# Start-up rework of the hand-synchronised Flamingo kernel: order of key transposes, token and weight loads, query transposes, weight signs and inverse roots

A Trainium2 kernel in raw Bass, reviewed for correctness before it was run.

## The reference

~~~python
import numpy as np
import jax
import jax.numpy as jnp
def _softmax(x, axis=-1):
    return jax.nn.softmax(x, axis=axis)
def _gelu(x):
    return jax.nn.gelu(x, approximate=True)
def _silu(x):
    return jax.nn.silu(x)
def _sigmoid(x):
    return jax.nn.sigmoid(x)
def _layernorm(x, axis=-1, eps=1e-05):
    m = jnp.mean(x, axis=axis, keepdims=True)
    v = jnp.var(x, axis=axis, keepdims=True)
    return (x - m) / jnp.sqrt(v + eps)
def _scatter_add(tgt, idx, src, axis=0):
    return tgt.at[idx].add(src)
def _segment_sum(src, seg, n):
    return jax.ops.segment_sum(src, seg, n)
kernel_name = 'mk_flamingo_gated_d1_seqx_r8_f2a7e4'
def setup_inputs(seed: int=0):
    np.random.seed(seed)
    _w = jnp.asarray
    def _rec_inputs():
        import jax
        import jax.numpy as jnp
        _rk = jax.random.key(seed)
        x = 7.22e-05 + 1 * jax.random.normal(jax.random.fold_in(_rk, 1), (16, 128, 256), jnp.float32)
        _lenS = 128 - jax.random.randint(jax.random.fold_in(_rk, 7), (16,), 0, max(1, 128 // 4) + 1, jnp.int32)
        _lenS2 = 128 - jax.random.randint(jax.random.fold_in(_rk, 8), (16,), 0, max(1, 128 // 4) + 1, jnp.int32)
        _ctx_512P = jax.random.normal(jax.random.fold_in(_rk, 11), (16, 16, 64), jnp.float32)
        _ctx_512c = jax.random.dirichlet(jax.random.fold_in(_rk, 511), 0.3 * jnp.ones((16,), jnp.float32), (16, 128))
        _ctx_512t = jnp.einsum('bsk,bkd->bsd', _ctx_512c, _ctx_512P)
        _ctx_512t = _ctx_512t * jax.lax.rsqrt(jnp.mean(jnp.square(_ctx_512t)) + 1e-12) * 0.953939
        ctx_512 = -0.000514642 + 1.00011 * (_ctx_512t + 0.3 * jax.random.normal(jax.random.fold_in(_rk, 611), (16, 128, 64), jnp.float32))
        _g = jax.random.normal(jax.random.fold_in(_rk, 9001), (2, 1), jnp.float32)
        _g = jnp.sign(_g) * jnp.maximum(jnp.abs(_g), 1.0) + (_g == 0) * 1.0
        g_xattn = _g[0]
        g_ffn = _g[1]
        return (x, ctx_512, g_xattn, g_ffn)
    x, ctx_512, g_xattn, g_ffn = _rec_inputs()
    def _L0_xattn_setup():
        import jax, jax.numpy as jnp
        import numpy as np
        B, S, E = (2, 256, 256)
        QH, KVH = (32, 8)
        D = E // QH
        G = QH // KVH
        DROPOUT = 1.0
        key = jax.random.key(seed)
        k1, k2, k3 = jax.random.split(key, 3)
        q = jax.random.normal(k1, (B, S, E), dtype=jnp.float32)
        k = jax.random.normal(k2, (B, S, E // G), dtype=jnp.float32)
        v = jax.random.normal(k3, (B, S, E // G), dtype=jnp.float32)
        return {'q': q, 'k': k, 'v': v}
    _L0_xattn_all = _L0_xattn_setup()
    _L0_xattn_in = {k: v for k, v in _L0_xattn_all.items() if k in ()}
    del _L0_xattn_all
    def _L0_ffn_setup():
        import jax, jax.numpy as jnp
        import numpy as np
        @jax.custom_vjp
        def ste_sign(x):
            return jnp.sign(x)
        def _ste_fwd(x):
            return (jnp.sign(x), None)
        def _ste_bwd(_, g):
            return (g,)
        ste_sign.defvjp(_ste_fwd, _ste_bwd)
        D_MODEL = 256
        D_HIDDEN = 1024
        key = jax.random.key(seed)
        k_x, k_up, k_dn = jax.random.split(key, 3)
        x = jax.random.normal(k_x, (2, 256, D_MODEL), dtype=jnp.float32)
        up_weight = jax.random.normal(k_up, (D_HIDDEN, D_MODEL), dtype=jnp.float32) * 0.02
        down_weight = jax.random.normal(k_dn, (D_MODEL, D_HIDDEN), dtype=jnp.float32) * 0.02
        up_scale = jnp.ones((D_HIDDEN,), dtype=jnp.float32)
        down_scale = jnp.ones((D_MODEL,), dtype=jnp.float32)
        output_scale = jnp.ones((1,), dtype=jnp.float32)
        return {'x': x, 'up_weight': up_weight, 'down_weight': down_weight, 'up_scale': up_scale, 'down_scale': down_scale, 'output_scale': output_scale}
    _L0_ffn_all = _L0_ffn_setup()
    _L0_ffn_in = {k: v for k, v in _L0_ffn_all.items() if k in ('up_weight', 'down_weight', 'up_scale', 'down_scale', 'output_scale')}
    del _L0_ffn_all
    return {'x': x, 'ctx_512': ctx_512, 'g_xattn': g_xattn, 'g_ffn': g_ffn, 'L0_ffn_up_weight': _L0_ffn_in['up_weight'], 'L0_ffn_down_weight': _L0_ffn_in['down_weight'], 'L0_ffn_up_scale': _L0_ffn_in['up_scale'], 'L0_ffn_down_scale': _L0_ffn_in['down_scale'], 'L0_ffn_output_scale': _L0_ffn_in['output_scale']}
def reference(x, ctx_512, g_xattn, g_ffn, L0_ffn_up_weight, L0_ffn_down_weight, L0_ffn_up_scale, L0_ffn_down_scale, L0_ffn_output_scale):
    import jax
    import jax.numpy as jnp
    def _L0_xattn_ref(q, k, v):
        import jax, jax.numpy as jnp
        import numpy as np
        B, S, E = (2, 256, 256)
        QH, KVH = (32, 8)
        D = E // QH
        G = QH // KVH
        DROPOUT = 1.0
        b, s, _ = q.shape
        qh = q.reshape(b, s, KVH, G, D).transpose(0, 2, 3, 1, 4)
        kh = k.reshape(b, s, KVH, D).transpose(0, 2, 1, 3)
        vh = v.reshape(b, s, KVH, D).transpose(0, 2, 1, 3)
        scale = 1.0 / jnp.sqrt(jnp.float32(D))
        scores = jnp.einsum('bkgsd,bktd->bkgst', qh, kh) * scale
        attn = jax.nn.softmax(scores, axis=-1) / DROPOUT
        out = jnp.einsum('bkgst,bktd->bkgsd', attn, vh)
        return out.transpose(0, 3, 1, 2, 4).reshape(b, s, E)
    def _L0_ffn_ref(x, up_weight, down_weight, up_scale, down_scale, output_scale):
        import jax, jax.numpy as jnp
        import numpy as np
        @jax.custom_vjp
        def ste_sign(x):
            return jnp.sign(x)
        def _ste_fwd(x):
            return (jnp.sign(x), None)
        def _ste_bwd(_, g):
            return (g,)
        ste_sign.defvjp(_ste_fwd, _ste_bwd)
        D_MODEL = 256
        D_HIDDEN = 1024
        up_w = ste_sign(up_weight)
        down_w = ste_sign(down_weight)
        hidden = jnp.einsum('bsd,hd->bsh', x, up_w) * up_scale
        hidden = jax.nn.relu(hidden)
        out = jnp.einsum('bsh,dh->bsd', hidden, down_w) * down_scale
        return out * output_scale
    x = x + jnp.tanh(g_xattn[0]) * _L0_xattn_ref(_layernorm(x, axis=-1), ctx_512, ctx_512)
    x = x + jnp.tanh(g_ffn[0]) * _L0_ffn_ref(_layernorm(x, axis=-1), L0_ffn_up_weight, L0_ffn_down_weight, L0_ffn_up_scale, L0_ffn_down_scale, L0_ffn_output_scale)
    return x
_drawn_inputs = setup_inputs
def setup_inputs(seed=0):
    import zlib
    import numpy as np
    out = dict(_drawn_inputs(seed))
    spreads = {'L0_ffn_up_scale': (1.0, 0.2), 'L0_ffn_down_scale': (1.0, 0.2)}
    factors = {}
    for name, (base, spread) in spreads.items():
        noise = np.random.default_rng([zlib.crc32(name.encode()), seed]).standard_normal(out[name].shape)
        drawn = base * np.exp(spread * noise) if base else spread * noise
        out[name] = jnp.asarray(drawn.astype(out[name].dtype))
    for name, factor in factors.items():
        out[name] = (out[name] * factor).astype(out[name].dtype)
    return out
~~~

## The kernel before

This version passed the check below.

Parts that the change does not touch are left out, as marked.

~~~python
import concourse.bass as bass
from concourse import mybir
from contextlib import ExitStack
def flamingo_kernel(nc: bass.Bass, x, ctx_in, g_xattn, g_ffn, up_w, down_w, up_s, down_s, out_s, out):
    fp32, bf16, fp16 = mybir.dt.float32, mybir.dt.bfloat16, mybir.dt.float16
    ALU, ACT, AX = mybir.AluOpType, mybir.ActivationFunctionType, mybir.AxisListType
    B, S, E = x.shape
    KF = ctx_in.shape[2]
    D = 8
    KVH = KF // D
    QH = E // D
    G = QH // KVH
    JP = KVH // 2
    HID = up_w.shape[0]
    HK = HID // 128
    FC = E // 128
    GB = 4
    NG = B // GB
    EPS = 1e-5
    SCALE = float(D) ** -0.5
    SHIFT = float(2 ** 20)
    UP_TARGET = 64.0
    ONE = 3 * D
    NC = KVH
    PIPE = 4
    es = ExitStack()
    with es:
        def sb(name, shape, dt):
            return es.enter_context(nc.sbuf_tensor(name, shape, dt))
        def pb(name, shape, dt):
            return es.enter_context(nc.psum_tensor(name, shape, dt))
        def sem(name):
            return es.enter_context(nc.semaphore(name))
        X = sb("X", [128, B, E], fp32)
        CTX = sb("CTX", [128, B, KF], fp32)
        KP = sb("KP", [128, B * KVH, 2, 32], bf16)
        KR = sb("KR", [128, B * KVH, D], fp32)
        KTA = sb("KTA", [128, B, JP * 128], bf16)
        KTS = [sb(f"KTS{i}", [128, JP, 128], bf16) for i in range(2)]
        KTT = [sb(f"KTT{i}", [128, JP, 128], bf16) for i in range(2)]
        VA = sb("VA", [128, B, KVH * 32], fp32)
        V = [sb(f"V{i}", [128, KVH, 32], fp32) for i in range(2)]
        Q = sb("Q", [128, QH, D], fp32)
        QS = sb("QS", [128, QH, 2, 32], fp16)
        QT = [sb(f"QT{i}", [128, JP, G * 128], fp16) for i in range(4)]
        NM = [sb(f"NM{i}", [128, 2, 2, 2, G], fp32) for i in range(2)]
        MP = sb("MP", [128, 2, 2, 2, G], fp16)
        MT = [sb(f"MT{i}", [32, 128], fp16) for i in range(2)]
        P = [sb(f"P{i}", [128, KVH, G * 128], fp32) for i in range(2)]
        OS = [sb(f"OS{i}", [128, G * 128], fp32) for i in range(2)]
        RC = [sb(f"RC{i}", [128, G, 4], fp32) for i in range(2)]
        AO = [sb(f"AO{i}", [128, 2, 4, G, D], fp32) for i in range(2)]
# ... lines 53 to 57 left out
        HALF = sb("HALF", [128, B], fp32)
        IDF = sb("IDF", [128, 128], fp32)
        IDH = sb("IDH", [128, 128], fp16)
        GX = sb("GX", [128, 1], fp32)
        TX = sb("TX", [128, 1], fp32)
        GF = sb("GF", [128, 1], fp32)
        TF = sb("TF", [128, 1], fp32)
        OSC = sb("OSC", [128, 1], fp32)
        DS = sb("DS", [128, E], fp32)
        CS = sb("CS", [128, E], fp32)
        US = sb("US", [128, HK], fp32)
        UN = sb("UN", [128, HK], fp32)
# ... lines 70 to 74 left out
        UW = sb("UW", [128, HK, E], fp32)
        DW = sb("DW", [128, FC, HID], fp32)
        SU = sb("SU", [128, HK, E], fp16)
        SD = sb("SD", [128, FC, HID], fp16)
        UT = sb("UT", [128, HK * FC, 128], fp16)
        DT = sb("DT", [128, FC, HK, 128], fp16)
        WF = [w[:, :, :].rearrange("p a b -> p (a b)") for w in (UW, DW)]
        WS = [w[:, :, :].rearrange("p a b -> p (a b)") for w in (SU, SD)]
        ST2 = sb("ST2", [128, GB, 6], fp32)
        MV2 = sb("MV2", [128, GB, 2], fp32)
        VE2 = sb("VE2", [128, GB], fp32)
        RS2 = sb("RS2", [128, GB], fp32)
        XN = sb("XN", [128, GB, E], fp32)
        XH = sb("XH", [128, 2, GB, E], fp16)
        XT = sb("XT", [128, 2, FC, GB * 128], fp16)
        HF = [sb(f"HF{i}", [128, 512], fp32) for i in range(2)]
        HP = [sb(f"HP{i}", [128, 2, 512], fp16) for i in range(4)]
        YS = sb("YS", [128, GB, E], fp32)
        PS_ = [pb(f"PS{i}", [128, 512], fp32) for i in range(2)]
        PT_ = [pb(f"PT{i}", [128, 512], fp32) for i in range(2)]
        PQ = pb("PQ", [128, 512], fp32)
        PM = pb("PM", [128, 512], fp32)
        PO = pb("PO", [128, 512], fp32)
        PX = pb("PX", [128, 512], fp32)
        PQh, PMh = PQ[:, :].bitcast(fp16), PM[:, :].bitcast(fp16)
        UPB = [PS_[0], PS_[1], PM]
        YB = [PT_[0], PT_[1], PO, PX]
        ld_ctx = [sem(f"ld_ctx{i}") for i in range(2)]
        ld_x = [sem(f"ld_x{i}") for i in range(NG)]
        ld_small = sem("ld_small")
        ld_g = sem("ld_g")
        ld_w = [sem(f"ld_w{i}") for i in range(2)]
        ident = sem("ident")
        zeroed = sem("zeroed")
        k_hi, k_r1, k_mid0, k_mid, k_lo, k_twice = (
            sem(n) for n in ("k_hi", "k_r1", "k_mid0", "k_mid", "k_lo", "k_twice"))
        v_ready = sem("v_ready")
        kt_ld = [sem(f"kt_ld{i}") for i in range(NG)]
        st_ready, mv_ready, ve_ready, rs_ready, nb_ready = (
            sem(n) for n in ("st_ready", "mv_ready", "ve_ready", "rs_ready", "nb_ready"))
        tx_ready = sem("tx_ready")
        q_ready, hi_ready, lo_ready = sem("q_ready"), sem("hi_ready"), sem("lo_ready")
        qt_ld = [sem(f"qt_ld{i}") for i in range(2)]
        kts_ld = [sem(f"kts_ld{i}") for i in range(2)]
        ktt_ld = [sem(f"ktt_ld{i}") for i in range(2)]
        v_ld = [sem(f"v_ld{i}") for i in range(2)]
        s_done, max_done = sem("s_done"), sem("max_done")
        mh_ready, mp_ready, mtr_done, mt_ready = sem("mh_ready"), sem("mp_ready"), sem("mtr_done"), sem("mt_ready")
        m_ld = [sem(f"m_ld{i}") for i in range(2)]
        t_done, exp_done = sem("t_done"), sem("exp_done")
        pv_done, os_ready, otr_done = sem("pv_done"), sem("os_ready"), sem("otr_done")
        rc_ready, ao_ready, x1_ready = sem("rc_ready"), sem("ao_ready"), sem("x1_ready")
        sign_done, wt_ld = sem("sign_done"), [sem(f"wt_ld{i}") for i in range(2)]
        um_ready, uma_ready, us_step, un_ready, cs_ready = (
            sem(n) for n in ("um_ready", "uma_ready", "us_step", "un_ready", "cs_ready"))
        st2_ready, mv2_ready, ve2_ready, rs2_ready, xn_ready, xh_ready, xl_ready = (
            sem(n) for n in ("st2_ready", "mv2_ready", "ve2_ready", "rs2_ready", "xn_ready", "xh_ready", "xl_ready"))
        xtr_done, xt_ready = sem("xtr_done"), sem("xt_ready")
        up_done, hf_ready, hh_ready, hl_ready, down_done, y_done = (
            sem(n) for n in ("up_done", "hf_ready", "hh_ready", "hl_ready", "down_done", "y_done"))
        ys_ready, y_ready, stored = sem("ys_ready"), sem("y_ready"), sem("stored")
        block = es.enter_context(nc.Block())
        HEAD, TAIL = (-2, -1, 0, 1), (B - 2, B - 1, B)
        LOOP = (2, B - 2)
        def steps(engine, step):
            for t in HEAD:
                step(t, t % PIPE, t)
            with engine.Fori(0, (LOOP[1] - LOOP[0]) // PIPE) as i:
                for u in range(PIPE):
                    step(i * PIPE + LOOP[0] + u, (LOOP[0] + u) % PIPE, None)
            for t in TAIL:
                step(t, t % PIPE, t)
        STAT = (slice(0, 1), slice(1, GB)) + tuple(slice(n * GB, n * GB + GB) for n in range(1, NG))
        KROWS = (slice(0, GB * KVH), slice(GB * KVH, B * KVH))
        def has(t, d):
            return t is None or 0 <= t + d < B
        def turn(t, par, d):
            odd = (par + d) % 2
            return (t + d - odd) // 2 + 1 if isinstance(t, int) else (t + (d - odd)) // 2 + 1
        @block.sync
        def _(sp):
            def load_context(i):
                bs = (slice(0, GB), slice(GB, B))[i]
                sp.dma_start(CTX[:, bs, :], ctx_in[bs, :, :].rearrange("b s f -> s b f")).then_inc(ld_ctx[i], 16)
            def load_tokens(n):
                sp.dma_start(X[:, n * GB:(n + 1) * GB, :],
                             x[n * GB:(n + 1) * GB, :, :].rearrange("b s f -> s b f")).then_inc(ld_x[n], 16)
            load_context(0)
            load_tokens(0)
            load_context(1)
            load_tokens(1)
            def later_loads():
                sp.dma_start(UW[:, :, :], up_w.rearrange("(k p) f -> p k f", p=128)).then_inc(ld_w[0], 16)
                for n in range(2, NG):
                    load_tokens(n)
                sp.dma_start(DW[:, :, :], down_w.rearrange("(c p) h -> p c h", p=128)).then_inc(ld_w[1], 16)
            def keys(n):
                sp.wait_ge(k_twice, 1 if n == 0 else 2)
                bs = slice(n * GB, (n + 1) * GB)
                sp.dma_start_transpose(
                    KTA[:, bs, :].rearrange("p b (j t) -> p (b j) t", j=JP),
                    KP[:, n * GB * KVH:(n + 1) * GB * KVH, :, :].rearrange("p j o c -> p (j o c)")).then_inc(kt_ld[n], 16)
            def queries(b, r, place):
                sp.dma_start_transpose(
                    QT[place][:, 2 * r:2 * r + 2, :].rearrange("p j (g t) -> p (j g) t", g=G),
                    QS[:, QH // 2 * r:QH // 2 * (r + 1), :, :].rearrange("p h c r -> p (h c r)")).then_inc(qt_ld[r], 16)
            def signs(n):
                sp.wait_ge(sign_done, 4 * (n + 1))
                dst = UT[:, :, :] if n == 0 else DT[:, :, :, :].rearrange("p c k n -> p (c k) n")
                sp.dma_start_transpose(dst, WS[n]).then_inc(wt_ld[n], 16)
            def shift_rows(b, hf, place):
                sp.dma_start(QT[place][ONE:128:32, 2 * hf:2 * hf + 2, :], MT[hf][:, :]).then_inc(m_ld[hf], 16)
            def step(t, place, tt):
                par, nxt = place % 2, 1 - place % 2
                if has(tt, 2):
                    if tt is None or tt >= 0:
                        sp.wait_ge(s_done, NC * (t + 1))
                    if tt == -2:
                        keys(0)
                        sp.wait_ge(kt_ld[0], 16)
                    sp.dma_start(KTS[par][:, :, :], KTA[:, bass.ds(t + 2, 1), :].rearrange(
                        "p o (j t) -> p (o j) t", j=JP)).then_inc(kts_ld[par], 16)
                if has(tt, 1):
                    if tt is None or tt >= 1:
                        sp.wait_ge(t_done, NC * t)
                    sp.dma_start(KTT[nxt][:, :, :], KTA[:, bass.ds(t + 1, 1), :].rearrange(
                        "p o (j t) -> p (o j) t", j=JP)).then_inc(ktt_ld[nxt], 16)
                if has(tt, 0):
                    sp.wait_ge(mt_ready, 2 * t + 2)
                    shift_rows(t, 1, place)
                if has(tt, 1):
                    if tt == -1:
                        sp.wait_ge(v_ready, 3)
                    if has(tt, 2):
                        sp.wait_ge(lo_ready, 2 * (t + 2) + 1)
                    if tt is None or tt >= 1:
                        sp.wait_ge(pv_done, 2 * t)
                    sp.dma_start(V[nxt][:, :, :], VA[:, bass.ds(t + 1, 1), :].rearrange(
                        "p o (j c) -> p (o j) c", j=KVH)).then_inc(v_ld[nxt], 16)
                if has(tt, 2):
                    if tt == -2:
                        sp.wait_ge(lo_ready, 1)
                    queries(t + 2, 0, (place + 2) % 4)
                    sp.wait_ge(lo_ready, 2 * (t + 2) + 2)
                if has(tt, 1):
                    sp.wait_ge(mt_ready, 2 * (t + 1) + 1)
                    shift_rows(t + 1, 0, (place + 1) % 4)
                if has(tt, 2):
                    queries(t + 2, 1, (place + 2) % 4)
                if tt == -2:
                    later_loads()
                if tt == -1:
                    for n in range(1, NG):
                        keys(n)
                    signs(0)
                if tt == HEAD[-1]:
                    signs(1)
                    for n in range(1, NG):
                        sp.wait_ge(kt_ld[n], 16)
            steps(sp, step)
            for n in range(NG):
                for i in range(GB):
                    sp.wait_ge(y_ready, n * GB + i + 1)
                    sp.dma_start(out[n * GB + i, :, :], X[:, n * GB + i, :]).then_inc(stored, 16)
            sp.wait_ge(stored, 16 * B)
        @block.gpsimd
        def _(pool):
            nc.gpsimd.memset(IDF[:, :], 0.0).then_inc(zeroed, 1)
            pool.wait_ge(zeroed, 1)
            nc.gpsimd.affine_select(out=IDF[:, :], in_=IDF[:, :], compare_op=ALU.not_equal, fill=1.0, base=0,
                                    pattern=[[-1, 128]], channel_multiplier=1).then_inc(ident, 1)
            nc.gpsimd.memset(HALF[:, :], -0.5).then_inc(x1_ready, 1)
            va = VA[:, :, :].rearrange("p b (j c) -> p (b j) c", c=32)
            nc.gpsimd.memset(va[:, :, D:D + 1], 1.0).then_inc(v_ready, 1)
            nc.gpsimd.memset(va[:, :, D + 1:32], 0.0).then_inc(v_ready, 1)
            def inverse_roots(n):
                pool.wait_ge(x1_ready, 1)
                pool.wait_ge(ve_ready, n + 1)
                nc.gpsimd.tensor_tensor(RS1[:, STAT[n]], VE1[:, STAT[n]], HALF[:, STAT[n]],
                                        ALU.pow).then_inc(rs_ready, 1)
            def step(t, place, tt):
                par = place % 2
                if tt == -2:
                    inverse_roots(0)
                    inverse_roots(1)
                if has(tt, 2):
                    for r in range(2):
                        hs = slice(QH // 2 * r, QH // 2 * (r + 1))
                        pool.wait_ge(hi_ready, 2 * (t + 2) + r + 1)
                        nc.gpsimd.tensor_tensor(
                            QS[:, hs, 1, 0:ONE].rearrange("p h (r d) -> p h r d", d=D),
                            Q[:, hs, :].rearrange("p h (o d) -> p h o d", o=1).to_broadcast([128, QH // 2, 3, D]),
                            QS[:, hs, 0, 0:ONE].rearrange("p h (r d) -> p h r d", d=D),
                            ALU.subtract).then_inc(lo_ready, 1)
                if tt in (-1, 0, 1):
                    inverse_roots(tt + 3)
                if tt == B - 2:
                    pool.wait_ge(ve2_ready, 1)
                    nc.gpsimd.tensor_tensor(RS2[:, :], VE2[:, :], HALF[:, 0:GB], ALU.pow).then_inc(rs2_ready, 1)
                if has(tt, -1):
                    pool.wait_ge(ao_ready, 2 * t)
                    xb = X[:, bass.ds(t - 1, 1), :].rearrange("p o f -> p (o f)")
                    nc.gpsimd.tensor_tensor(xb, xb, AO[1 - par][:, :, :, :, :].rearrange("p h c g d -> p (h c g d)"),
                                            ALU.add).then_inc(x1_ready, 1)
                if tt == 0:
                    pool.wait_ge(um_ready, 1)
                    nc.gpsimd.partition_all_reduce(uma[:, :], um[:, :], 128,
                                                   bass.bass_isa.ReduceOp.max).then_inc(uma_ready, 1)
            steps(pool, step)
            with pool.Fori(0, NG - 1) as n:
                pool.wait_ge(ve2_ready, n + 2)
                nc.gpsimd.tensor_tensor(RS2[:, :], VE2[:, :], HALF[:, 0:GB], ALU.pow).then_inc(rs2_ready, 1)
        @block.scalar
        def _(act):
            act.dma_start(GX[:, :], g_xattn[None, :].to_broadcast([128, 1])).then_inc(ld_g, 16)
            act.dma_start(GF[:, :], g_ffn[None, :].to_broadcast([128, 1])).then_inc(ld_g, 16)
            act.dma_start(OSC[:, :], out_s[None, :].to_broadcast([128, 1])).then_inc(ld_small, 16)
            act.dma_start(DS[:, :], down_s[None, :].to_broadcast([128, E])).then_inc(ld_small, 16)
            act.dma_start(US[:, :], up_s.rearrange("(k p) -> p k", p=128),
                          allow_slow_non_contiguous=True).then_inc(ld_small, 16)
            def middle():
                act.wait_ge(k_r1, 2)
                nc.scalar.copy(KP[:, KROWS[1], 0, D:2 * D], KR[:, KROWS[1], :]).then_inc(k_mid, 1)
            def values():
                act.wait_ge(ld_ctx[0], 16)
                act.wait_ge(ld_ctx[1], 16)
                act.wait_ge(tx_ready, 1)
                nc.scalar.mul(VA[:, :, :].rearrange("p b (j c) -> p (b j) c", c=32)[:, :, 0:D],
                              CTX[:, :, :].rearrange("p b (j d) -> p (b j) d", d=D), TX[:, 0:1]).then_inc(v_ready, 1)
            def sign(n, quarter):
                act.wait_ge(ld_w[n], 16)
                w = slice(quarter * HK * E // 4, (quarter + 1) * HK * E // 4)
                nc.scalar.activation(WS[n][:, w], WF[n][:, w], ACT.Sign).then_inc(sign_done, 1)
            act.wait_ge(ld_g, 32)
            nc.scalar.activation(TX[:, :], GX[:, :], ACT.Tanh).then_inc(tx_ready, 1)
            nc.scalar.activation(TF[:, :], GF[:, :], ACT.Tanh).then_inc(tx_ready, 1)
            def hidden(n, k, first, more):
                act.wait_ge(up_done, n * HK + k + 1)
                if k >= 2 or not first:
                    act.wait_ge(hl_ready, n * HK + k - 1)
                nc.scalar.activation(HF[k % 2][:, :], UPB[k % 3][:, :], ACT.Relu,
                                     scale=UN[:, k:k + 1]).then_inc(hf_ready, 1)
                if k >= 4:
                    act.wait_ge(down_done, n * (HK - 1) + k - 3)
                elif k == 3 and not first:
                    act.wait_ge(y_done, n * GB)
                elif not first:
                    act.wait_ge(down_done, n * (HK - 1) + k - 2)
                nc.scalar.activation(HP[k % 4][:, 0, :], UPB[k % 3][:, :], ACT.Relu,
                                     scale=UN[:, k:k + 1]).then_inc(hh_ready, 1)
                if k == 4 and more:
                    act.wait_ge(xn_ready, n + 2)
                    act.wait_ge(xtr_done, 2 * n + 2)
                    nc.scalar.copy(XH[:, 0, :, :], XN[:, :, :]).then_inc(xh_ready, 1)
            def layer_norm(b):
                for side in range(2):
                    nc.scalar.activation(
                        Q[:, :, :].rearrange("p (j g s) d -> p j g s d", j=JP, s=2)[:, :, :, side, :],
                        X[:, bass.ds(b, 1), :].rearrange(
                            "p o (j s g d) -> p (o j) s g d", j=JP, s=2, d=D)[:, :, side, :, :],
                        ACT.Identity, bias=NB1[:, bass.ds(b, 1)],
                        scale=RS1[:, bass.ds(b, 1)]).then_inc(q_ready, 1)
            def step(t, place, tt):
                par = place % 2
                if has(tt, 2):
                    if tt in HEAD:
                        act.wait_ge(nb_ready, 1 if tt == -2 else 2)
                    if tt is None or tt >= -1:
                        act.wait_ge(lo_ready, 2 * (t + 2))
                    layer_norm(t + 2)
                for c in range(NC):
                    if has(tt, 0):
                        act.wait_ge(t_done, NC * t + c + 1)
                        if tt is None or tt >= 2:
                            if c % 4 == 0:
                                act.wait_ge(pv_done, 2 * (t - 2) + c // 4 + 1)
                        nc.scalar.activation(P[par][:, c, :], PT_[c % 2][:, :], ACT.Exp,
                                             scale=SCALE).then_inc(exp_done, 1)
                    if c == 0 and has(tt, 2):
                        act.wait_ge(q_ready, 2 * (t + 3))
                        for r in range(2):
                            if tt != -2:
                                act.wait_ge(qt_ld[r], 16 * (t + 2))
                            hs = slice(QH // 2 * r, QH // 2 * (r + 1))
                            nc.scalar.copy(QS[:, hs, 0, 0:ONE].rearrange("p h (r d) -> p h r d", d=D),
                                           Q[:, hs, :].rearrange("p h (o d) -> p h o d", o=1).to_broadcast(
                                               [128, QH // 2, 3, D])).then_inc(hi_ready, 1)
                    if tt == -2:
                        if c == 1:
                            middle()
                            values()
                    if tt == -1 and c in (1, 3):
                        sign(0, c - 1)
                        sign(0, c)
                    if c == 2 and has(tt, -1):
                        act.wait_ge(pv_done, 2 * t)
                        if tt != 1:
                            act.wait_ge(otr_done, 2 * t - 2)
                        nc.scalar.copy(OS[1][:, :], PO[:, :]).then_inc(os_ready, 1)
                    if tt in (0, 1) and c in (1, 4):
                        sign(1, 2 * tt + c // 4)
                    if tt == B - 1:
                        if c < 2:
                            act.wait_ge(xn_ready, 1)
                            high = nc.scalar.copy(XH[:, 0, 2 * c:2 * c + 2, :], XN[:, 2 * c:2 * c + 2, :])
                            if c == 1:
                                high.then_inc(xh_ready, 1)
                        if c == 7:
                            act.wait_ge(un_ready, 1)
                            hidden(0, 0, True, True)
                    if tt == B and c == 2:
                        hidden(0, 1, True, True)
                    if c == 5 and has(tt, 0):
                        act.wait_ge(pv_done, 2 * t + 1)
                        if tt is None or tt >= 1:
                            act.wait_ge(otr_done, 2 * t - 1)
                        nc.scalar.copy(OS[0][:, :], PO[:, :]).then_inc(os_ready, 1)
                if tt == HEAD[-1]:
                    act.wait_ge(nb_ready, len(STAT))
            steps(act, step)
            for k in range(2, HK):
                hidden(0, k, True, True)
            with act.Fori(1, NG - 1) as n:
                for k in range(HK):
                    hidden(n, k, False, True)
            for k in range(HK):
                hidden(NG - 1, k, False, False)
        @block.vector
        def _(dve):
            CX = CTX[:, :, :].rearrange("p b (j d) -> p (b j) d", d=D)
            nc.vector.memset(KP[:, :, 0, ONE + 1:32], 0.0)
            nc.vector.memset(KP[:, :, 0, ONE:ONE + 1], SHIFT)
            nc.vector.memset(QS[:, :, :, ONE:32], 0.0)
            dve.wait_ge(ident, 1)
            nc.vector.tensor_copy(IDH[:, :], IDF[:, :]).then_inc(ident, 1)
            def high_rest(i):
                ks = KROWS[i]
                dve.wait_ge(ld_ctx[i], 16)
                nc.vector.tensor_copy(KP[:, ks, 0, 0:D], CX[:, ks, :]).then_inc(k_hi, 1)
                if i:
                    offsets(0)
                dve.wait_ge(k_hi, i + 1)
                nc.vector.tensor_tensor(KR[:, ks, :], CX[:, ks, :], KP[:, ks, 0, 0:D], ALU.subtract).then_inc(k_r1, 1)
            def low_twice(i):
                ks = KROWS[i]
                if i:
                    dve.wait_ge(k_mid, 1)
                else:
                    dve.wait_ge(k_r1, 1)
                    nc.vector.tensor_copy(KP[:, ks, 0, D:2 * D], KR[:, ks, :]).then_inc(k_mid0, 1)
                    dve.wait_ge(k_mid0, 1)
                nc.vector.tensor_tensor(KP[:, ks, 0, 2 * D:3 * D], KR[:, ks, :], KP[:, ks, 0, D:2 * D],
                                        ALU.subtract).then_inc(k_lo, 1)
                dve.wait_ge(k_lo, i + 1)
                nc.vector.tensor_copy(KP[:, ks, 1, :], KP[:, ks, 0, :]).then_inc(k_twice, 1)
            def statistics(b):
                dve.wait_ge(ld_x[b // GB], 16)
                nc.vector.bn_stats(ST1[:, b, :], X[:, b, :]).then_inc(st_ready, 1)
            def aggregates(n):
                for b in range(STAT[n].start, STAT[n].stop):
                    dve.wait_ge(st_ready, b + 1)
                    nc.vector.bn_aggr(MV1[:, b, :], ST1[:, b, :]).then_inc(mv_ready, 1)
                dve.wait_ge(mv_ready, STAT[n].stop)
                nc.vector.tensor_scalar(VE1[:, STAT[n]], MV1[:, STAT[n], 1], EPS, None, ALU.add).then_inc(ve_ready, 1)
            def offsets(n):
                r = STAT[n]
                dve.wait_ge(rs_ready, n + 1)
                nc.vector.scalar_tensor_tensor(NB1[:, r], MV1[:, r, 0], -1.0, RS1[:, r], ALU.mult,
                                               ALU.mult).then_inc(nb_ready, 1)
            high_rest(0)
            low_twice(0)
            statistics(0)
            aggregates(0)
            high_rest(1)
            for b in range(1, GB):
                statistics(b)
            aggregates(1)
            low_twice(1)
            offsets(1)
            for b in range(GB, 2 * GB - 1):
                statistics(b)
            def largest_scale():
                dve.wait_ge(ld_small, 48)
                nc.vector.tensor_reduce(um[:, :], US[:, :], AX.X, ALU.max,
                                        apply_absolute_value=True).then_inc(um_ready, 1)
            def output_factors():
                dve.wait_ge(uma_ready, 1)
                nc.vector.tensor_scalar(umg[:, :], uma[:, :], 1e-30, None, ALU.max).then_inc(us_step, 1)
# ... lines 463 to 495 left out
            def tokens_out(n, p, first):
                dve.wait_ge(xtr_done, 2 * n + p + 1)
                if p == 0 and not first:
                    dve.wait_ge(up_done, HK * n)
                nc.vector.tensor_copy(XT[:, p, :, :].rearrange("p c n -> p (c n)"), PQh[:, 0:1024]).then_inc(xt_ready, 1)
# ... lines 501 to 508 left out
            def shift_high(b, hf, par, first):
                dve.wait_ge(max_done, NC * b + 4 * hf + 4)
                if not first:
                    dve.wait_ge(mtr_done, 2 * b + hf)
                nc.vector.tensor_scalar(MP[:, :, 0, :, :].rearrange("p s a g -> p s (a g)"),
# ... lines 514 to 521 left out
            def shift_out(b, hf, first):
                dve.wait_ge(mtr_done, 2 * b + hf + 1)
                if not first:
                    dve.wait_ge(m_ld[hf], 16 * b)
                nc.vector.tensor_copy(MT[hf][:, :], PMh[0:32, 0:128]).then_inc(mt_ready, 1)
# ... lines 527 to 530 left out
            def normalise(b, hf, par, old):
# ... lines 532 to 534 left out
                nc.vector.tensor_tensor(
                    AO[par][:, hf, :, :, :].rearrange("p c g d -> p g c d"), by_head[:, :, :, 0:D],
                    RC[hf][:, :, :].rearrange("p g (c o) -> p g c o", o=1).to_broadcast([128, G, 4, D]),
                    ALU.mult).then_inc(ao_ready, 1)
            def step(t, place, tt):
                par, nxt = place % 2, 1 - place % 2
                if tt == -2:
                    statistics(2 * GB - 1)
# ... lines 543 to 597 left out
            def group(n, first, more):
                for k in range(HK):
                    if more and k == 1:
                        dve.wait_ge(st2_ready, (n + 1) * GB + GB)
                    if not (first and k < 2):
                        hidden_low(n, k)
                    if more:
# ... lines 605 to 624 left out
            group(0, True, True)
            with dve.Fori(1, NG - 1) as n:
                group(n, False, True)
            group(NG - 1, False, False)
        @block.tensor
        def _(pe):
# ... lines 631 to 635 left out
            warm(PX, 20)
            def scores(b, c, par, place):
                rows = slice(64 * (c % 2), 64 * (c % 2) + 64)
                for g in range(G):
                    last = nc.tensor.matmul(PS_[c % 2][:, g * 128:(g + 1) * 128],
                                            QT[place][rows, c // 2, g * 128:(g + 1) * 128],
                                            KTS[par][rows, c // 2, :], start=True, stop=True)
                last.then_inc(s_done, 1)
            def shifted(b, c, par, place):
                rows = slice(64 * (c % 2), 64 * (c % 2) + 64)
                nc.tensor.matmul(PT_[c % 2][:, :], KTT[par][rows, c // 2, :], QT[place][rows, c // 2, :],
                                 start=True, stop=True).then_inc(t_done, 1)
            def sums(b, hf, par):
# ... lines 649 to 661 left out
            def tokens(n, p, first):
                if p == 0:
                    pe.wait_ge(xh_ready, n + 1)
                    if not first:
                        pe.wait_ge(xt_ready, 2 * n)
                else:
                    pe.wait_ge(xl_ready, n + 1)
                    pe.wait_ge(xt_ready, 2 * n + 1)
# ... lines 670 to 675 left out
            def up(n, k, first):
# ... lines 677 to 682 left out
                if k >= 3:
                    pe.wait_ge(hh_ready, n * HK + k - 2)
                elif not first:
                    pe.wait_ge(hh_ready, n * HK + (-1, 0, -2)[k])
                for p in range(2):
# ... lines 688 to 690 left out
                last.then_inc(up_done, 1)
            def step(t, place, tt):
                par, nxt = place % 2, 1 - place % 2
                if has(tt, 1):
                    pe.wait_ge(kts_ld[nxt], 16 * turn(t, par, 1))
                    pe.wait_ge(qt_ld[0], 16 * (t + 2))
                    if tt != -1:
                        pe.wait_ge(max_done, NC * (t + 1) - 1)
                    scores(t + 1, 0, nxt, (place + 1) % 4)
                for c in range(NC):
                    if has(tt, 1) and c + 1 < NC:
                        if c + 1 == 4:
                            pe.wait_ge(qt_ld[1], 16 * (t + 2))
                        if tt != -1 or c >= 1:
                            pe.wait_ge(max_done, NC * (t + 1) + c)
                        scores(t + 1, c + 1, nxt, (place + 1) % 4)
                    if has(tt, 0):
                        if c == 0:
                            pe.wait_ge(ktt_ld[par], 16 * turn(t, par, 0))
                            pe.wait_ge(m_ld[0], 16 * (t + 1))
                        if c == 4:
                            pe.wait_ge(m_ld[1], 16 * (t + 1))
                        if tt != 0 or c >= 2:
                            pe.wait_ge(exp_done, NC * t + c - 1)
                        shifted(t, c, par, place)
                    if c == 0 and has(tt, 0):
                        pe.wait_ge(mt_ready, 2 * t + 1)
# ... lines 718 to 754 left out
            def down(n, k, first):
# ... lines 756 to 758 left out
                for i in range(GB):
                    if k == 0:
                        if not first:
                            pe.wait_ge(ys_ready, n * GB + i - GB + 1)
                        elif i == 0:
                            pe.wait_ge(exp_done, NC * B)
                        elif i == 2:
                            pe.wait_ge(os_ready, 2 * B)
                        elif i == 3:
                            pe.wait_ge(ao_ready, 2 * B)
                    for p in range(2):
# ... lines 770 to 775 left out
            def group(n, first, more):
                for k in range(HK + 2):
                    if k < HK and not (first and k < 3):
                        up(n, k, first)
                    if k >= 2:
# ... lines 781 to 783 left out
            group(0, True, True)
            with pe.Fori(1, NG - 1) as n:
                group(n, False, True)
            group(NG - 1, False, False)
_INS = ['x', 'ctx_512', 'g_xattn', 'g_ffn', 'L0_ffn_up_weight', 'L0_ffn_down_weight', 'L0_ffn_up_scale',
        'L0_ffn_down_scale', 'L0_ffn_output_scale']
def kernel(**inputs):
# ... lines 791 to 796 left out
    for name in _INS:
        a = _np.ascontiguousarray(inputs[name])
        arrays[f"in_{name}"] = a
        args.append(nc.dram_tensor(f"in_{name}", a.shape, _mybir.dt.from_np(a.dtype), kind="ExternalInput").ap())
    args.append(nc.dram_tensor("out_0", inputs['x'].shape, _mybir.dt.float32, kind="ExternalOutput").ap())
# ... lines 802 to 805 left out
~~~

## The change

The change shortens the path to the first attention batch. The first batch's keys are transposed straight from `KP` into `KTS[0]` and `KTT[0]`, without going through `KTA`. The remaining key transposes and token loads are spread over the head steps, and in those steps both halves of a query transpose go out before the wait for the shift rows. Feed-forward weight loads move to steps 0 and 1, their signs and transposes move to the last two attention steps, and the second inverse-root call on GpSimd runs after the first low-part subtraction.

~~~diff
--- before.py
+++ after.py
@@ -162,13 +162,15 @@
             load_context(0)
             load_tokens(0)
             load_context(1)
             load_tokens(1)
-            def later_loads():
-                sp.dma_start(UW[:, :, :], up_w.rearrange("(k p) f -> p k f", p=128)).then_inc(ld_w[0], 16)
-                for n in range(2, NG):
-                    load_tokens(n)
-                sp.dma_start(DW[:, :, :], down_w.rearrange("(c p) h -> p c h", p=128)).then_inc(ld_w[1], 16)
+            def load_weights(n):
+                if n == 0:
+                    sp.dma_start(UW[:, :, :], up_w.rearrange("(k p) f -> p k f", p=128)).then_inc(ld_w[0], 16)
+                else:
+                    sp.dma_start(DW[:, :, :], down_w.rearrange("(c p) h -> p c h", p=128)).then_inc(ld_w[1], 16)
+            def first_keys(dst, signal):
+                sp.dma_start_transpose(dst[:, :, :], KP[:, 0:KVH, :, :].rearrange("p j o c -> p (j o c)")).then_inc(signal, 16)
             def keys(n):
                 sp.wait_ge(k_twice, 1 if n == 0 else 2)
                 bs = slice(n * GB, (n + 1) * GB)
                 sp.dma_start_transpose(
@@ -188,14 +190,20 @@
                 par, nxt = place % 2, 1 - place % 2
                 if has(tt, 2):
                     if tt is None or tt >= 0:
                         sp.wait_ge(s_done, NC * (t + 1))
-                    if tt == -2:
-                        keys(0)
+                    if tt == -1:
                         sp.wait_ge(kt_ld[0], 16)
+                if tt == -2:
+                    sp.wait_ge(k_twice, 1)
+                    first_keys(KTS[0], kts_ld[0])
+                    first_keys(KTT[0], ktt_ld[0])
+                    keys(0)
+                    load_tokens(2)
+                elif has(tt, 2):
                     sp.dma_start(KTS[par][:, :, :], KTA[:, bass.ds(t + 2, 1), :].rearrange(
                         "p o (j t) -> p (o j) t", j=JP)).then_inc(kts_ld[par], 16)
-                if has(tt, 1):
+                if has(tt, 1) and tt != -1:
                     if tt is None or tt >= 1:
                         sp.wait_ge(t_done, NC * t)
                     sp.dma_start(KTT[nxt][:, :, :], KTA[:, bass.ds(t + 1, 1), :].rearrange(
                         "p o (j t) -> p (o j) t", j=JP)).then_inc(ktt_ld[nxt], 16)
@@ -215,21 +223,27 @@
                     if tt == -2:
                         sp.wait_ge(lo_ready, 1)
                     queries(t + 2, 0, (place + 2) % 4)
                     sp.wait_ge(lo_ready, 2 * (t + 2) + 2)
+                if tt in HEAD:
+                    queries(t + 2, 1, (place + 2) % 4)
                 if has(tt, 1):
                     sp.wait_ge(mt_ready, 2 * (t + 1) + 1)
                     shift_rows(t + 1, 0, (place + 1) % 4)
-                if has(tt, 2):
+                if has(tt, 2) and tt not in HEAD:
                     queries(t + 2, 1, (place + 2) % 4)
                 if tt == -2:
-                    later_loads()
+                    keys(1)
                 if tt == -1:
-                    for n in range(1, NG):
-                        keys(n)
-                    signs(0)
+                    load_tokens(3)
+                    keys(2)
+                if tt == 0:
+                    keys(3)
+                    load_weights(0)
+                if tt in (B - 2, B - 1):
+                    signs(tt - (B - 2))
                 if tt == HEAD[-1]:
-                    signs(1)
+                    load_weights(1)
                     for n in range(1, NG):
                         sp.wait_ge(kt_ld[n], 16)
             steps(sp, step)
             for n in range(NG):
@@ -255,9 +269,8 @@
             def step(t, place, tt):
                 par = place % 2
                 if tt == -2:
                     inverse_roots(0)
-                    inverse_roots(1)
                 if has(tt, 2):
                     for r in range(2):
                         hs = slice(QH // 2 * r, QH // 2 * (r + 1))
                         pool.wait_ge(hi_ready, 2 * (t + 2) + r + 1)
@@ -265,9 +278,9 @@
                             QS[:, hs, 1, 0:ONE].rearrange("p h (r d) -> p h r d", d=D),
                             Q[:, hs, :].rearrange("p h (o d) -> p h o d", o=1).to_broadcast([128, QH // 2, 3, D]),
                             QS[:, hs, 0, 0:ONE].rearrange("p h (r d) -> p h r d", d=D),
                             ALU.subtract).then_inc(lo_ready, 1)
-                if tt in (-1, 0, 1):
+                if tt in HEAD:
                     inverse_roots(tt + 3)
                 if tt == B - 2:
                     pool.wait_ge(ve2_ready, 1)
                     nc.gpsimd.tensor_tensor(RS2[:, :], VE2[:, :], HALF[:, 0:GB], ALU.pow).then_inc(rs2_ready, 1)
@@ -362,18 +375,17 @@
                     if tt == -2:
                         if c == 1:
                             middle()
                             values()
-                    if tt == -1 and c in (1, 3):
-                        sign(0, c - 1)
-                        sign(0, c)
                     if c == 2 and has(tt, -1):
                         act.wait_ge(pv_done, 2 * t)
                         if tt != 1:
                             act.wait_ge(otr_done, 2 * t - 2)
                         nc.scalar.copy(OS[1][:, :], PO[:, :]).then_inc(os_ready, 1)
-                    if tt in (0, 1) and c in (1, 4):
-                        sign(1, 2 * tt + c // 4)
+                    if tt == B - 2 and c % 2:
+                        sign(0, c // 2)
+                    if tt == B - 1 and c % 2:
+                        sign(1, c // 2)
                     if tt == B - 1:
                         if c < 2:
                             act.wait_ge(xn_ready, 1)
                             high = nc.scalar.copy(XH[:, 0, 2 * c:2 * c + 2, :], XN[:, 2 * c:2 * c + 2, :])
~~~

## The check

The check is the build for the chip, then a run in the instruction-level simulator with its race detector on. The run must end, and the outputs must be finite and agree with the reference within bounds. The ways it can end:

A. it passes
B. a data race: two accesses to the same memory (SBUF, PSUM or DRAM) that nothing orders, a PSUM bank conflict among them
C. a semaphore race: a wait that different increments can meet, or an increment or clear that is not ordered with a wait and can change what the wait sees
D. deadlock or hang: instructions wait on each other for ever, whether the build finds the cycle, the simulator stops, or the run times out
E. NaN or inf turns up in an output or on the way
F. wrong values: finite, but they differ from the reference by more than the check allows
G. a read of memory that was never written or still holds another tile's data, or an access out of bounds
H. the build refuses the kernel: no space, an operand or instruction that the hardware rules do not allow, or a check of the builder such as low-precision accumulation
I. the chip stops the program with an error

## The review, before the run

Sizes: B=16, NG=4, KVH=8, JP=4, NC=8. The head is t=-2..1, the loop covers 2..13, and the tail is 14..16.

**Direct keys.** `first_keys` reads `KP[:, 0:KVH, :, :]`, which is 8·2·32 = 512 columns or four 128-blocks. These are blocks 0..3 of what `keys(0)` writes for batch 0, so the layout is the same. `sp.wait_ge(k_twice, 1)` covers the read, because `KROWS[0]` is rows 0:32. All transposes are issued from SP, so there is only one transposing stream.

**`kts_ld` and `ktt_ld` counts.**
- `kts_ld[0]` rises at t=-2 and again at t=0, the latter behind `s_done` ≥ 8.
- `ktt_ld[0]` rises at t=-2. The old t=-1 copy is suppressed by `tt != -1`, and the next rise is at t=1 behind `t_done` ≥ 8.
- `ktt_ld[1]` first rises at t=0.
- `turn(-1,1,1)`, `turn(0,0,0)` and `turn(1,1,0)` all give 1, so the waits of 16 match.
- Neither buffer is rewritten before its readers finish.

**`KTA`.** SP waits `kt_ld[0]` at t=-1, before reading batch 1. Groups 1..3 are issued at t=-2, -1 and 0, and are awaited at `HEAD[-1]`, before t=2 reads batch 4.

**`keys(1)` at t=-2.** It needs `k_twice` 2. The chain is `low_twice(1)`, then `k_mid` from `middle()`, then `k_r1` 2, then `offsets(0)`, then `rs_ready` 1. Nothing in it needs a later SP instruction.

**GpSimd order.**
- `inverse_roots(tt + 3)` over HEAD gives 1, 2, 3, 4 after call 0, so all five `STAT` ranges are covered once.
- Call 1 now follows `hi_ready` 1 and 2. ScalarE produces those from `nb_ready` 1, which needs only `rs_ready` 1.
- `offsets(1)` follows `low_twice(1)` on VectorE, so its later release does not hold up `k_twice`.
- No cycle.

**Query halves.**
- In HEAD, `queries(t+2, 1)` writes places 0..3 for the first time, so there is no reuse hazard.
- It follows `lo_ready` 2(t+2)+2. From t=-1 on, that implies ScalarE already saw `qt_ld[1]` ≥ 16(t+2), so two transposes never share that semaphore in flight.
- `shift_rows(t+1, 0)` targets another place. Its own rows are ordered after the transpose through scores, maxima and `mt_ready`.

**Signs.**
- c = 1, 3, 5, 7 gives quarters 0..3, so `sign_done` reaches 4 in step 14 and 8 in step 15.
- SP blocks on 4 at the end of step 14, after `shift_rows(14,1)` and `shift_rows(15,0)`. ScalarE's c=7 there needs only step-14 scores and shifts, so it arrives.
- `shift_rows(15,1)` is merely delayed; PE needs it at c=4 of step 15.
- In step 15, the last `sign(1, 3)` comes before `hidden(0,0)` in ScalarE's code, so ScalarE does not wait on `up` first.
- Weights land from steps 0 and 1 and are guarded by `ld_w`. Each weight is loaded once and signed once.

**Least trusted: consumers in the elided lines.**
- PE must not wait on `wt_ld` before the tail. The first feed-forward tokens need `XH`, whose high part is copied at `tt == B - 1`, so no use of `UT` can come earlier. A needless early wait would deadlock, but the natural places are `up` and `down`.
- `load_tokens(3)` now sits after SP's wait for `mt_ready` 1. If VectorE took statistics of batches 12..15 before `shift_out(0, 0)`, the two would wait on each other. GpSimd's schedule needs `ve_ready` 4 at t=0 and 5 only at t=1. That suggests group 2 at t=-1 and group 3 at t=0, after that shift.
- `load_tokens(2)` goes out at t=-2 behind `k_twice` 1 alone, which comes before any group-2 statistics.

**Safe.** For `tt` None, `None in HEAD` is false, so loop steps keep the old order. `later_loads` has no remaining caller. `X`, `UW` and `DW` have no earlier writer. Arithmetic, dtypes and PSUM use are unchanged; the transpose destinations stay two-byte and start at multiples of 32 bytes.

Chances: A 86%, B 3%, C 2%, D 6%, E 0.5%, F 1%, G 0.5%, H 1%, I 0%.

Forecast: A.

## The result

The version passed the check.

## Which parts matter

Each of these was run through the same check:

- the change without its part at lines 192 to 197 (from `if tt == -2:`) of the kernel before: deadlocked ("DeadlockException: Deadlock detected! / simulate(): machine quiescent with 32 timeline(s) still parked — deadlock: /   core 0 I-1256: parked on SemWait { wait: SyncWait { sync_type: semaphore, id: 104, ant_name: Some("ld_x2"), wait_mode: sem_ge_imm, wait_value: Some(16), wait_reg: None }, receive_overhead_ns: 7 }")

## Why

**Token loads.** The change deletes `later_loads`, whose four DMAs were two token loads and two weight loads. Each has exactly one new home: `load_tokens(2)` at t=-2, `load_tokens(3)` at t=-1, `load_weights(0)` at t=0 and `load_weights(1)` at `HEAD[-1]`, which is t=1.

The run with a part left out confirms how much hangs on this. Lines 192 to 197 of the kernel before are replaced by the part that holds the only call `load_tokens(2)`. Without that part the old key path returns, but `later_loads` stays deleted.

The waiter is most likely `dve.wait_ge(ld_x[b // GB], 16)` in `statistics`, for batches 8 to 11; those calls are in left-out lines. The holder would be the SP load at t=-2, early in SP's code, and it no longer exists. Nothing raises `ld_x2`, and the tool reports a wait on it for 16. This is a missing increment, not a cycle. The message names no engine; the only printed wait on `ld_x` is VectorE's.

That run says nothing about whether `first_keys` is right, since the restored path was the one in the version before, which had passed.

**Direct keys.** `first_keys` transposes `KP[:, 0:KVH, :, :]`, 512 columns, giving the four blocks that `keys(0)` writes for batch 0. `sp.wait_ge(k_twice, 1)` orders it after `low_twice(0)`.

The counts hold because each old batch-0 copy is replaced by one transpose with one increment of 16:
- `kts_ld[0]` rises at t=-2 and next at t=0. PE's waits at t=-1 and t=1 are 16 and 32.
- `ktt_ld[0]` rises at t=-2 and next at t=1. PE's waits at t=0 and t=2 are 16 and 32.

Dropping `tt != -1` would let the t=-1 copy raise `ktt_ld[0]` to 32. PE's wait of 32 at t=2 would then pass without the batch-2 copy (not run).

**`KTA`.** The wait on `kt_ld[0]` moves to t=-1, ahead of the first read of `KTA`, which is now batch 1. Groups 1 to 3 are still waited for at `HEAD[-1]`, before t=2 reads batch 4.

**Queries.** In the head, `queries(t + 2, 1, ...)` writes places 0 to 3 for the first time, so leaving ahead of the `mt_ready` wait overwrites nothing live.

**Inverse roots.** `inverse_roots(tt + 3)` over `HEAD` covers 1 to 4, and call 0 stands before. Call 1 now follows `hi_ready` 2, which rests on `nb_ready` 1 and so on `rs_ready` 1, already given.

**Signs.** `sign_done` reaches 4 in step 14 and 8 in step 15, matching `4 * (n + 1)`. In step 15 the sign at c=7 stands before `hidden(0, 0, True, True)`. Placed after it, ScalarE would wait on `up_done` before giving the eighth sign (not run).

**Not settled.** PE's waits on `wt_ld` and VectorE's statistics for groups 2 and 3 are in left-out lines; the pass shows they fit, not by what margin. No other part was left out singly, and no timing is shown.

## On a chip

The simulator pass does not show whether start-up is faster on a chip, nor how the closely issued `first_keys` and `keys(0)` transposes behave there. The Trainium skill's DMA page warns of silent corruption when transposes of different descriptor streams overlap; every printed DMA transpose here is issued from SP, so the printed code keeps to one stream.

## The review in hindsight

The forecast was right. The deciding step was counting `kts_ld` and `ktt_ld` rises against `turn` and noting that the t=-1 copy "is suppressed by `tt != -1`". It also placed `load_tokens(2)` at t=-2 "behind `k_twice` 1 alone"; the run without that part shows this call is what `ld_x2` depends on.

One sentence is too narrow: "ScalarE's c=7 there needs only step-14 scores and shifts". PE's program order puts `scores(t + 1, c + 1, ...)` ahead of `shifted(t, c, ...)`, so step 14 also runs the scores of batch 15 and waits on their `max_done`. The conclusion stands: SP issued the queries and the `KTS` copy for batch 15 in step 13. `shift_rows(14, 1)` and `shift_rows(15, 0)` also precede SP's wait for the signs. The review named the two shift rows but not the queries and the `KTS` copy for batch 15.

The two doubts it left open, PE's waits on `wt_ld` and the time of the group-3 statistics, lie in left-out lines and could not be closed by reading.

## What to carry to other kernels

When a helper that issues several DMAs is dissolved, list each DMA with its semaphore and find its one new call. Where nothing else raises its semaphore, a load that loses its call leaves its waiter parked for ever, as happened to the wait on `ld_x2` in the run with the part left out. When a direct transfer replaces a copy, recount the semaphore's rises against every wait and check that the old copy is skipped for exactly that step. Check that DMA transposes stay on one issuing stream, or that the later stream's first transpose waits for the earlier stream's full completion count, as the Trainium skill's DMA page requires of two streams.
